# A change to a kernel

A Trainium2 kernel in raw Bass. Each change is traced through the code before it is run; then its result is given, and at the end why.

## The inputs

From the reference program:

~~~python
kernel_name = 'mk_gnn_preln_d2_gnn_r8_20d13c'
~~~

The reference program's inputs, by name, type and shape:

~~~text
x: float32 [1250, 512]
src: int32 [20000]
dst: int32 [20000]
L0_gnn_norm1_g: float32 [512]
L0_gnn_norm1_b: float32 [512]
L0_gnn_norm2_g: float32 [512]
L0_gnn_norm2_b: float32 [512]
L0_gnn_W_conv: float32 [512, 512]
L0_gnn_b_conv: float32 [512]
L0_gnn_Wq: float32 [512, 512]
L0_gnn_Wk: float32 [512, 512]
L0_gnn_Wv: float32 [512, 512]
L0_gnn_Wo: float32 [512, 512]
L0_gnn_proj: float32 [256, 64]
L1_gnn_eps: float32 []
L1_gnn_W1: float32 [512, 1024]
L1_gnn_b1: float32 [1024]
L1_gnn_g1: float32 [1024]
L1_gnn_be1: float32 [1024]
L1_gnn_W2: float32 [1024, 512]
L1_gnn_b2: float32 [512]
L1_gnn_g2: float32 [512]
L1_gnn_be2: float32 [512]
~~~

## The kernel

This version passes the check below. Parts that the changes do not touch are left out, as marked.

~~~python
from contextlib import ExitStack
import concourse.bass as bass
from concourse import mybir
F32 = mybir.dt.float32
F32R = mybir.dt.float32r
F16 = mybir.dt.float16
F8 = mybir.dt.float8e4
I32 = mybir.dt.int32
U8 = mybir.dt.uint8
ALU = mybir.AluOpType
ACT = mybir.ActivationFunctionType
AX = mybir.AxisListType
P = 128
KIB = 1024
N, D, HID, E = 1250, 512, 1024, 20000
HEADS, DH, M, MAXN = 8, 64, 256, 256
LN_EPS = BN_EPS = 1e-5
KEPS = 1e-6
T = 10
L = N // T
FB = D // P
HB = HID // P
# ... lines 23 to 36 left out
COLS = [(0, 450), (450, 400), (850, 400)]
NC = len(COLS)
# ... lines 39 to 45 left out
PARAMS = [("n1g", FB), ("n1b", FB), ("n2g", FB), ("n2b", FB), ("bc", FB),
          ("b1", HB), ("g1", HB), ("be1", HB), ("b2", FB), ("g2", FB), ("be2", FB)]
NPAR = sum(n for _, n in PARAMS)
PAR0 = {}
for _n, _k in PARAMS:
    PAR0[_n] = sum(k for _, k in PARAMS[:len(PAR0)])
SLOTS = [s.split() for s in (
    "hT0 hT1 hT2 K0 RG K1", "hT3 hT4 PT Q0", "hT5 hT6 N1 Q1", "hT7 hT8 N0 hT9 UK0", "FR P", "UQ0 V0", "MX0 V1", "QT0",
    "G0 UK1", "KV0 UQ1 R0 G1", "O0 R1 G2", "G3 R2 MX1", "QT1 R3 G4", "KV1 UK2 R4 G5", "O1 UQ2 R5 G6", "R6 G7",
# ... lines 55 to 61 stand in the diff
LAST_IN_1 = max(t for t in range(NW) if COUNT_BANK[t])
assert len(SLOTS) == NW + 1
LAST = "A31 F2 D2 A02 A12 A22 A32".split()
A1_FIRST = [(f, c) for f in (0, 1) for c in range(NC)]
A1_REST = [(f, c) for c in range(NC) for f in (2, 3)]
PAIR_BANKS = {f"UK{g}": (2, 3) for g in range(4)} | {f"{u}{g}": (4, 5) for g in range(4) for u in ("UQ", "QT")}
LONE_BANKS = {name: bank for bank, names in enumerate((
    "", "G1 G3 G5 G7 G9 A00 A20 A01 A21", "K0 N1 D1 TA0", "K1 F1 TA1", "PT Q1 WO0", "RG Q0 N0 WO1",
    "hT0 hT2 hT4 hT6 hT8 P MX0 MX1 MX2 MX3 KV0 KV1 KV2 KV3 O0 O1 O2 O3",
    "hT1 hT3 hT5 hT7 hT9 FR V0 V1 G0 G2 G4 G6 G8 D0 A10 A30 A11"))
# ... lines 72 to 74 left out
def plan_banks():
    place, used = {}, [0] * 8
    def take(name, bank):
        place[name] = (bank, used[bank])
        used[bank] += 1
    take("codes", 2)
    take("ranges", 3)
    for slot in SLOTS:
        for name in slot:
            if name in PAIR_BANKS:
                for bank in PAIR_BANKS[name]:
                    take(f"{name}.{bank % 2}", bank)
            elif name in LONE_BANKS:
                take(name, LONE_BANKS[name])
    for name, bank in zip(LAST, LAST_BANKS):
        take(name, bank)
# ... lines 91 to 93 left out
    take("x1", 7)
# ... lines 95 to 101 left out
    for b in range(HB):
        for c in range(NC):
# ... lines 104 to 112 left out
    for j, bank in enumerate(END_BANKS):
# ... lines 114 to 117 left out
OUT_TILES = [(0, 4), (4, 8), (8, 10)]
# ... lines 119 to 124 left out
PLACE = plan_banks()
class Own:
    def __init__(self, eng, sem):
        self.eng, self.sem, self.n = eng, sem, 0
    def mark(self, ins):
        self.n += 1
        ins.then_inc(self.sem, 1)
        return self.n
    def after(self, n):
        self.eng.wait_ge(self.sem, n)
    def step(self, ins):
        self.after(self.mark(ins))
def gnn_kernel(nc, x, src, dst, params, eps, w_conv, wq, wk, wv, wo, proj, w1, w2, out):
    with ExitStack() as ctx:
        sems = {}
        def sem(name):
            if name not in sems:
                sems[name] = ctx.enter_context(nc.semaphore(name))
            return sems[name]
        def place(name, shape, dt, kib):
            pad = nc.sbuf_tensor(name + "_at", [P, int(kib * KIB)], U8)
            pad.__enter__()
            it = nc.sbuf_tensor(name, shape, dt)
            t = it.__enter__()
            it.__exit__(None, None, None)
            pad.__exit__(None, None, None)
            return t
# ... lines 152 to 185 left out
        mv_f = place("mv_f", [P, HB, 2], F32, 86.84375)
        mv_row = place("mv_row", [L, T, 2], F32, 86.90625)
        bn_tmp = place("bn_tmp", [P, 2, HB], F32, 87)
        bn_s = place("bn_s", [P, HB], F32, 87.09375)
# ... lines 190 to 192 left out
        ln_s = place("ln_s", [L, T], F32, 87.25)
        ln_b = place("ln_b", [L, T], F32, 87.3125)
# ... lines 195 to 204 left out
        hh = place("hh", [L, T, D], F16, 45)
        hl = place("hl", [L, T, D], F16, 55)
        hT = place("hT", [P, FB, N], F32, 65)
        ring = place("ring", [CH, 2, G, CODES], F16, 112.75)
        S = place("S", [CH, 2, P, G], F16, 128.5)
# ... lines 210 to 215 left out
        attn = place("attn", [P, 2, D], F32, 174.25)
        attnT = place("attnT", [P, FB, MAXN], F32, 178.25)
        HR = T
        hring = place("hring", [L, HR, D], F32, 182.25)
        x_in = [place(f"x_in{n}", [L, 2, D], F32, at) for n, at in enumerate((45, 49, 53, 57, 61))]
# ... lines 221 to 227 left out
        qfT = place("qfT", [P, 2, 2, MAXN], F32, 194.25)
# ... lines 229 to 238 left out
        wC = place("wC", [P, FB, D], F32, 92)
        hn_hi = place("hn_hi", [P, 2, FB, L], F16, 132.5)
        hn_lo = place("hn_lo", [P, 2, FB, L], F16, 134.46875)
        wC_hi = place("wC_hi", [P, FB, D], F16, 100)
        wC_lo = place("wC_lo", [P, FB, D], F16, 104)
# ... lines 244 to 248 left out
        x1 = place("x1", [L, T, D], F32, 154)
# ... lines 250 to 252 left out
        sq1 = place("sq1", [P, 2, HID], F32, 138)
        w2_s = [place(f"w2_s{half}", [P, HB // 2, D], F32, at) for half, at in enumerate((112.75, 120.75))]
        w2_hi = place("w2_hi", [P, HB, D], F16, 198.25)
        w2_lo = place("w2_lo", [P, HB, D], F16, 190.25)
        sq2 = place("sq2", [P, HB // 2, D], F32, 198.25)
        ssq_w, mean_w, scale_w, undo_w = ([place(f"{kind}_w{layer}", [P, 2], F32, 85 + 0.0625 * k + 0.015625 * layer)
                                          for layer in range(2)]
# ... lines 260 to 265 stand in the diff
        ur = place("ur", [P, 2, N], F32, 74.8125)
        orr = place("orr", [P, 2, N], F32, 28)
        banks = [ctx.enter_context(nc.psum_tensor(f"bank{i}", [P, 512], F32)) for i in range(8)]
        full = [sem(f"full{i}") for i in range(8)]
        free = [sem(f"free{i}") for i in range(8)]
        def open_group(eng, name):
            bank, turn = PLACE[name]
            if turn:
                eng.wait_ge(free[bank], turn)
            return banks[bank]
        def close_group(ins, name):
            ins.then_inc(full[PLACE[name][0]], 1)
        def read_group(eng, name):
            bank, turn = PLACE[name]
            eng.wait_ge(full[bank], turn + 1)
            return banks[bank]
        def free_group(ins, name):
            ins.then_inc(free[PLACE[name][0]], 1)
# ... lines 284 to 290 left out
        def pcol(name, k=0, n=1):
            return par[:, PAR0[name] + k:PAR0[name] + k + n]
# ... lines 293 to 303 left out
        def store(eng, f, j, r):
            t0, t1 = out_tiles(f)[j]
            eng.dma_start(out_t[r, t0:t1, f * P:(f + 1) * P], x1[r, t0:t1, f * P:(f + 1) * P])\
# ... lines 307 to 310 left out
        def _(sp):
# ... lines 312 to 324 left out
            sp.wait_ge(full[PLACE["K1"][0]], PLACE["K1"][1] + 1)
            sp.dma_start(wB[:], w_t(wv)).then_inc(sem("d_wB"), 16)
            sp.wait_ge(full[PLACE["Q1"][0]], PLACE["Q1"][1] + 1)
            sp.dma_start(wA[:], w_t(wo)).then_inc(sem("d_wA"), 16)
            sp.wait_ge(full[PLACE["V1"][0]], PLACE["V1"][1] + 1)
            sp.dma_start(w1_s[1][:], w_t(w1)[:, 2:4, :]).then_inc(sem("d_w11"), 16)
            sp.wait_ge(sem("s_wcl"), 1)
            sp.wait_ge(full[PLACE["G0"][0]], PLACE["G0"][1] + 1)
# ... lines 333 to 336 left out
            sp.wait_ge(full[PLACE["WO1"][0]], PLACE["WO1"][1] + 1)
# ... lines 338 to 342 left out
            for f in range(FB):
                for n, j in enumerate(out_order(f)):
                    sp.wait_ge(sem("s_out"), 3 * f + n + 1)
# ... lines 346 to 349 left out
        def _(pool):
# ... lines 351 to 382 left out
            def row_scales(i, n, done):
                s, b = ln_s[:, i:i + n], ln_b[:, i:i + n]
                own.step(pool.tensor_tensor(s, ln_tmp[:, 0, i:i + n], minus_half[0:L, 0:n], ALU.pow))
                pool.tensor_tensor(b, ln_tmp[:, 1, i:i + n], s, ALU.mult).then_inc(done, 1)
            def inverse_root(k, done):
                pool.tensor_tensor(bn_tmp[:, 1, k:k + 1], var_eps[:, k:k + 1], minus_half[:, 0:1], ALU.pow).then_inc(done, 1)
            def batch_scales(k, n, g, b, done):
# ... lines 390 to 393 left out
                pool.tensor_tensor(t, b, bn_tmp[:, 0, k:k + n], ALU.subtract).then_inc(done, 1)
# ... lines 395 to 401 left out
            batch_scales(0, FB, pcol("n1g", 0, FB), pcol("n1b", 0, FB), sem("s_bn1"))
            pool.wait_ge(sem("s_bn1"), 1)
            factor = wscale[:, 0:1].broadcast_to([P, FB])
            pool.tensor_tensor(bn_0[:, 0, :], bn_s[:, 0:FB], factor, ALU.mult).then_inc(sem("s_bn0"), 1)
            pool.tensor_tensor(bn_0[:, 1, :], bn_t[:, 0:FB], factor, ALU.mult).then_inc(sem("s_bn0"), 1)
# ... lines 407 to 411 left out
            for f in range(FB - 1):
                pool.wait_ge(sem("s_mv2"), f + 1)
                batch_scales(f, 1, pcol("n2g", f), pcol("n2b", f), sem("s_bn2"))
            pool.wait_ge(sem("s_mv2"), FB)
            inverse_root(FB - 1, sem("s_root2"))
            def add_rows(i):
                pool.wait_ge(sem("s_hb"), i + 1)
                pool.wait_ge(sem("s_hhb"), i + 1)
                pool.tensor_tensor(x1[:, i, :], x1[:, i, :], hring1[:, i % 3, :], ALU.add).then_inc(sem("s_x1h"), 1)
            for i in range(T):
                pool.wait_ge(sem("s_mvb"), i + 1)
                row_scales(i, 1, sem("s_rsb"))
# ... lines 424 to 428 left out
            def low_agg1(order):
                nonlocal n
                for f, ci in order:
                    c0, w = COLS[ci]
                    pool.wait_ge(sem("s_agh1"), n + 1)
                    pool.tensor_tensor(agg_lo[:, f, c0:c0 + w], aggf[:, n % 4, 0:w],
                                       agg_hi[:, f, c0:c0 + w], ALU.subtract)\
# ... lines 436 to 439 left out
            def low_z(b):
                pool.wait_ge(sem("s_ah"), b + 1)
                pool.tensor_tensor(a_lo[:, b, :], zr[:, b % 2, :], a_hi[:, b, :], ALU.subtract)\
                    .then_inc(sem("s_al"), 1)
            for b in range(HB):
                pool.wait_ge(sem("s_mvz"), b + 1)
                batch_scales(b, 1, pcol("g1", b), pcol("be1", b), sem("s_bnz"))
                if b < HB - 1:
                    low_z(b)
            for f in range(FB - 1):
                pool.wait_ge(sem("s_mvu"), f + 1)
                batch_scales(f, 1, pcol("g2", f), pcol("be2", f), sem("s_bnu"))
            pool.wait_ge(sem("s_mvu"), FB)
            inverse_root(FB - 1, sem("s_rootu"))
        @block.scalar
        def _(act):
            act.wait_ge(sem("s_const"), NCONST)
            act.activation(neg_id[:], ident[:], ACT.Copy, scale=-1.0).then_inc(sem("s_negid"), 1)
            act.dma_start(par_r[:], params).then_inc(sem("d_par"), 16)
            for a in range(2):
                act.dma_start(proj_d[:, :, a * DH:(a + 1) * DH], proj.rearrange("(a p) d -> p a d", p=P))\
                   .then_inc(sem("d_par"), 16)
            act.dma_start(eps_col[:], eps.broadcast_to([P, 1])).then_inc(sem("d_par"), 16)
# ... lines 463 to 471 stand in the diff
                act.activation(hring[:, i % HR, :], x_tile(i), ACT.Relu,
                               bias=ln_b[:, i:i + 1], scale=ln_s[:, i:i + 1]).then_inc(sem("s_h"), 1)
            SCALE = float(DH) ** -0.25
            def attention(name):
                if name[:2] == "hT":
                    rows_T(int(name[2]))
                elif name == "PT":
                    ps = read_group(act, name)
                    copy(projT[:], ps[:, 0:M])
                    free_group(copy(par[:], ps[:, M:M + NPAR]), name)
                elif name[0] == "N":
                    ps = read_group(act, name)
                    free_group(copy(dg[:, int(name[1]), :], ps[0:HEADS, 0:MAXN]), name)
                elif name[0] == "V":
                    nt = int(name[1])
                    act.wait_ge(sem("s_vones"), 1)
                    ps = read_group(act, name)
                    free_group(copy(vaug[:, nt, :, 0:DH], ps[:].rearrange("p (h d) -> p h d", h=HEADS)), name)
                elif name in ("Q0", "Q1", "K0", "K1"):
                    a, f = "QK".index(name[0]), 2 * int(name[1])
                    ps = read_group(act, name)[:].rearrange("p (f n) -> p f n", f=2)
                    copy(tqk[:, a, f:f + 2, :], ps, SCALE).then_inc(sem("s_tqk"), 1)
                    free_group(act.activation(sq[:, a, f:f + 2, :], ps, ACT.Square, scale=SCALE), name)
                elif name[:2] == "MX":
                    g = int(name[2])
                    act.wait_ge(sem("s_nbk"), g + 1)
                    if g == 0:
                        act.wait_ge(full[PLACE["hT9"][0]], PLACE["hT9"][1] + 1)
                    if g >= 2:
                        act.wait_ge(full[PLACE[f"KV{g - 2}"][0]], PLACE[f"KV{g - 2}"][1] + 1)
                    for j, h in enumerate(heads_of(name)):
                        ps = read_group(act, f"UK{g}.{j}")
                        act.activation(kf[:, h % 4, 0, :], ps[:, 0:M], ACT.Exp, bias=nbk[:, h, 0:1])
                        act.activation(kf[:, h % 4, 1, :], ps[:, M:], ACT.Exp, bias=nbk[:, h, 1:2])\
                           .then_inc(sem("s_ek"), 1)
                    for j, h in enumerate(heads_of(name)):
                        act.wait_ge(sem("s_ek"), h + 1)
                        act.sem_inc(free[PLACE[f"UK{g}.{j}"][0]], 1)
                        act.activation(kf[:, h % 4], kf[:, h % 4], ACT.Identity, bias=keps[:, 0:1], scale=1.0 / 16)\
                           .then_inc(sem("s_kf"), 1)
                elif name[:2] == "UQ":
                    g = int(name[2])
                    if g:
                        act.wait_ge(full[PLACE[f"QT{g - 1}.1"][0]], PLACE[f"QT{g - 1}.1"][1] + 1)
                    else:
                        act.wait_ge(full[PLACE["hT5"][0]], PLACE["hT5"][1] + 1)
                    for j, h in enumerate(heads_of(name)):
# ... lines 519 to 524 left out
                        act.sem_inc(free[PLACE[f"UQ{g}.{j}"][0]], 1)
# ... lines 526 to 530 left out
                elif name[:2] == "QT":
                    g = int(name[2])
                    if g:
                        act.wait_ge(full[PLACE[f"O{g - 1}"][0]], PLACE[f"O{g - 1}"][1] + 1)
                    for j in range(2):
                        ps = read_group(act, f"{name}.{j}")
                        free_group(act.activation(qfT[:, j], ps[:].rearrange("p (m n) -> p m n", m=2), ACT.Identity,
                                                  bias=keps[:, 0:1], scale=1.0 / 16), f"{name}.{j}")
# ... lines 539 to 543 left out
            def normed(i):
# ... lines 545 to 547 left out
                if i == 2:
                    act.wait_ge(full[PLACE["G0"][0]], PLACE["G0"][1] + 1)
# ... lines 550 to 552 left out
                act.wait_ge(free[PLACE[f"hT{i}"][0]], PLACE[f"hT{i}"][1] + 1)
                for f in range(FB):
                    ins = act.activation(hn[:, i % 2, f, :], hT[:, f, i * L:(i + 1) * L], ACT.Identity,
                                         bias=b[:, f:f + 1], scale=s[:, f:f + 1])
# ... lines 557 to 560 left out
            def conv_weights_high():
                act.wait_ge(sem("s_wscale"), 1)
                act.activation(wC_hi[:], wC[:], ACT.Identity, scale=wscale[:, 0:1]).then_inc(sem("s_wch"), 1)
# ... lines 564 to 570 left out
            def weight_mean(layer):
                name = f"F{layer + 1}"
                ps = read_group(act, name)
                copy(mean_w[layer][:, 0:1], ps[:, 0:1], 1.0 / (D * HID)).then_inc(sem(f"s_mean_w{layer}"), 1)
                act.wait_ge(sem(f"s_mean_w{layer}"), 1)
                act.sem_inc(free[PLACE[name][0]], 1)
# ... lines 577 to 581 left out
            def conv_high(i):
                ps = read_group(act, f"G{i}")
                copy(hh[:, i, :], ps[0:L, :]).then_inc(sem("s_gh"), 1)
# ... lines 585 to 611 left out
            for t in range(len(SLOTS)):
# ... lines 613 to 617 left out
                for name in [n for n in SLOTS[t] if not late(n)] if t else ():
                    if name == "FR":
                        ps = read_group(act, name)
                        copy(wcol[:, 0:1], ps[:, 0:1], 1.0 / D).then_inc(sem("s_fr"), 1)
                        act.wait_ge(sem("s_fr"), 1)
                        act.sem_inc(free[PLACE[name][0]], 1)
# ... lines 624 to 640 left out
                if t < NW:
                    act.wait_ge(sem("s_win"), t + 1)
                    copy(at_of(AT, t), counts_of(t)).then_inc(sem("s_at"), 1)
                if "FR" in SLOTS[t]:
                    conv_weights_high()
                if t in SQ1_AT:
                    if t == SQ1_AT[0]:
                        act.wait_ge(full[PLACE["UQ3.1"][0]], PLACE["UQ3.1"][1] + 1)
# ... lines 649 to 655 left out
            act.wait_ge(full[PLACE["O3"][0]], PLACE["O3"][1] + 1)
# ... lines 657 to 661 left out
            for f in range(FB):
                act.wait_ge(sem("s_bn2"), f + 1)
                for y0, y1 in ([(0, N)], [(0, N)], [(0, L), (L, N)], Y_PIECES[1:])[f]:
                    y = hT[:, f, y0:y1]
                    act.activation(y, y, ACT.Identity, bias=bn_t[:, f:f + 1], scale=bn_s[:, f:f + 1])\
                       .then_inc(sem("s_yna"), 1)
            def rows_T1(i):
                ps = read_group(act, f"g{i}")
                if i == 0:
                    act.wait_ge(sem("s_agg_terms"), 1)
                free_group(act.activation(hT[:, :, i * L:(i + 1) * L],
                                          ps[:, 0:FB * L].rearrange("p (f l) -> p f l", f=FB),
                                          ACT.Identity, scale=agg_terms[:, 3:4]), f"g{i}")
            for i in range(T):
                act.wait_ge(sem("s_rsb"), i + 1)
                if i >= 3:
# ... lines 678 to 687 stand in the diff
            n = 0
            def high_agg1(order):
                nonlocal n
                for f, ci in order:
                    c0, w = COLS[ci]
                    act.wait_ge(sem("s_agf1"), n + 1)
                    copy(agg_hi[:, f, c0:c0 + w], aggf[:, n % 4, 0:w]).then_inc(sem("s_agh1"), 1)
# ... lines 695 to 697 left out
            def z_out(b, ci):
# ... lines 699 to 701 left out
                ps = read_group(act, f"Z{b}{ci}")
                if b == ci == 0:
                    act.wait_ge(sem("s_undo"), 1)
                ins = act.activation(zr[:, b % 2, c0:c0 + w], ps[:, 0:w], ACT.Identity, bias=pcol("b1", b),
                                     scale=undo_w[0][:, 0:1])
                free_group(ins, f"Z{b}{ci}")
            def z_norm(b):
                act.wait_ge(sem("s_bnz"), b + 1)
                for c0, w in [(0, N)] if b < HB - 1 else COLS:
                    z = zr[:, b % 2, c0:c0 + w]
                    act.activation(z, z, ACT.Relu, bias=bn_t[:, b:b + 1], scale=bn_s[:, b:b + 1])\
# ... lines 713 to 720 left out
            def u_out(f, ci):
                c0, w = COLS[ci]
                ps = read_group(act, f"U{f}{ci}")
                if f == FB - 1:
                    act.wait_ge(sem("s_end_stats"), ci + 1)
                ins = act.activation(ur[:, f % 2, c0:c0 + w], ps[:, 0:w], ACT.Identity, bias=pcol("b2", f),
                                     scale=undo_w[1][:, 0:1])
                free_group(ins, f"U{f}{ci}")
            def u_norm(f):
                act.wait_ge(sem("s_bnu"), f + 1)
                if f >= 2:
                    act.wait_ge(full[PLACE[f"out{f - 2}2"][0]], PLACE[f"out{f - 2}2"][1] + 1)
                if f == FB - 1:
                    for ci in range(NC):
                        bank, turn = PLACE[f"U{f}{ci}"]
                        act.wait_ge(free[bank], turn + 1)
                for j, (t0, t1) in enumerate(out_tiles(f)):
                    if f == FB - 1 and j in END_DVE:
                        continue
                    act.activation(orr[:, f % 2, t0 * L:t1 * L], ur[:, f % 2, t0 * L:t1 * L], ACT.Relu,
                                   bias=bn_t[:, f:f + 1], scale=bn_s[:, f:f + 1])\
# ... lines 742 to 749 left out
            for n, j in enumerate(END_ORDER):
                act.wait_ge(sem("s_out"), 3 * (FB - 1) + n + 1)
                store(act, FB - 1, j, ROWS[1])
        @block.vector
        def _(dve):
            own = Own(dve, sem("own_dve"))
# ... lines 756 to 786 left out
            dve.wait_ge(free[PLACE["ranges"][0]], PLACE["ranges"][1] + 1)
# ... lines 788 to 795 left out
            dve.sem_inc(sem("s_halves"), 1)
            dve.tensor_tensor(rng_f[:, 3:4], rng_f[:, 2:3], rng_f[:, 1:2], ALU.subtract).then_inc(sem("s_span"), 1)
            def window_rows():
                ps = read_group(dve, "RG")
                own.step(dve.tensor_copy(win_p[:], ps[0:NW, 0:4]))
                dve.sem_inc(free[PLACE["RG"][0]], 1)
# ... lines 802 to 807 left out
                dve.sem_inc(sem("s_ranges"), 1)
# ... lines 809 to 814 left out
            dve.wait_ge(free[PLACE["codes"][0]], PLACE["codes"][1] + 1)
            n_raw = [0]
            def attention(name):
                if name == "P":
# ... lines 819 to 821 left out
                    dve.wait_ge(free[PLACE[name][0]], PLACE[name][1] + 1)
                elif name[:2] == "UK":
# ... lines 824 to 827 left out
                    dve.sem_inc(sem("s_kmax"), 1)
                elif name[:2] == "MX":
# ... lines 830 to 833 left out
                    dve.sem_inc(free[PLACE[name][0]], 1)
                    dve.scalar_tensor_tensor(nbk[:, 2 * g:2 * g + 2, :], diag[:, 1, 2 * g:2 * g + 2, :], -1.0,
                                             kmaxall[:, 2 * g:2 * g + 2].unsqueeze(2).broadcast_to([P, 2, 2]),
                                             ALU.mult, ALU.subtract).then_inc(sem("s_nbk"), 1)
                elif name[:2] == "UQ":
                    for j, h in enumerate(heads_of(name)):
                        ps = read_group(dve, f"{name}.{j}")
                        own.step(dve.tensor_reduce(qmax[:, h, :], ps[:].rearrange("p (n m) -> p n m", n=2), AX.X, ALU.max))
                        dve.scalar_tensor_tensor(nbq[:, h, :], diag[:, 0, h, :], -1.0, qmax[:, h, :],
                                                 ALU.mult, ALU.subtract).then_inc(sem("s_nbq"), 1)
# ... lines 844 to 854 left out
                elif name[0] == "D":
# ... lines 856 to 860 left out
                    else:
                        dve.wait_ge(free[PLACE[name][0]], PLACE[name][1] + 1)
# ... lines 863 to 865 left out
                    if name in LAST:
                        dve.sem_inc(free[PLACE[name][0]], 1)
                elif name[:2] == "WO":
# ... lines 869 to 877 left out
                    dve.sem_inc(free[PLACE[name][0]], 1)
            n_deg = [0]
            def weight_low(layer, half):
# ... lines 881 to 884 left out
                dve.scalar_tensor_tensor(lo[:, ks, :], raw_w[half][:], scale_w[layer][:, 0:1], hi[:, ks, :],
                                         ALU.mult, ALU.subtract).then_inc(sem(f"s_w{layer + 1}l"), 1)
            def aggregate_terms():
# ... lines 888 to 894 left out
                dve.sem_inc(sem("s_agg_terms"), 1)
            def undo_terms():
# ... lines 897 to 902 left out
                dve.sem_inc(sem("s_undo"), 1)
            def feature_stats(f, ci, ap):
                return dve.bn_stats(st_f[:, f, ci, :], ap)
            def tile_stats(i):
                dve.wait_ge(free[PLACE[f"hT{i}"][0]], PLACE[f"hT{i}"][1] + 1)
                for f in range(FB):
                    own.mark(dve.bn_stats(st_1[:, f, i, :], hT[:, f, i * L:(i + 1) * L]))
            def normed_parts(i):
                dve.wait_ge(sem("s_hn"), i + 1)
                if i >= 3:
                    dve.wait_ge(full[PLACE[f"G{i - 2}"][0]], PLACE[f"G{i - 2}"][1] + 1)
                own.step(dve.tensor_copy(hn_hi[:, i % 2], hn[:, i % 2]))
                dve.tensor_tensor(hn_lo[:, i % 2], hn[:, i % 2], hn_hi[:, i % 2], ALU.subtract).then_inc(sem("s_hns"), 1)
# ... lines 916 to 929 left out
            def low_counts(t):
# ... lines 931 to 936 left out
                with dve.Else():
                    dve.wait_ge(sem("s_win"), t + 1)
                    dve.sem_inc(sem(f"s_lo{t % 2}"), 1)
# ... lines 940 to 967 left out
            def mean_rows(name):
# ... lines 969 to 975 left out
                if name in RAW:
                    dve.wait_ge(free[PLACE[name][0]], PLACE[name][1] + 1)
# ... lines 978 to 980 left out
                else:
                    ps = read_group(dve, name)
                    free_group(dve.tensor_tensor(tmp, ps[:, 0:w], rdb[:, c0:c0 + w], ALU.mult), name)
                    dve.wait_ge(free[PLACE[name][0]], PLACE[name][1] + 1)
# ... lines 985 to 1017 left out
            for t in range(NW):
# ... lines 1019 to 1030 left out
                for name in SLOTS[t - 1] if t else ():
                    if name[:2] == "hT":
                        tile_stats(int(name[2]))
                        if name == f"hT{T - 1}":
                            own.after(own.n)
                            for f in range(FB):
                                own.mark(dve.bn_aggr(mv_f[:, f, :], st_1[:, f].rearrange("p c s -> p (c s)")))
                            own.after(own.n)
                            feature_terms(0, FB).then_inc(sem("s_mv1"), 1)
                if t == SPLIT_AT:
                    dve.wait_ge(sem("s_wch"), 1)
                    dve.scalar_tensor_tensor(wC_lo[:], wC[:], wscale[:, 0:1], wC_hi[:], ALU.mult, ALU.subtract)\
# ... lines 1043 to 1046 left out
                    piece(name)
                    if name == "O3":
                        weight_low(0, 0)
            low_counts(NW - 1)
            weight_low(0, 1)
            aggregate_terms()
            for name in SLOTS[NW] + LAST:
                piece(name)
            def last_scales(k, g, b, root, done, meanwhile=lambda: None):
# ... lines 1056 to 1068 stand in the diff
                dve.tensor_tensor(hl[:, i, :], hring1[:, i % 3, :], hh[:, i, :], ALU.subtract)\
                   .then_inc(sem("s_hlb"), 1)
            for i in range(T):
                if i % 5 == 0:
                    dve.wait_ge(sem(f"d_x1{i // 5}"), 32)
                ps = read_group(dve, f"x{i}")
                ins = dve.tensor_tensor(x1[:, i, :], ps[0:L, :], x1[:, i, :], ALU.add)
                free_group(ins, f"x{i}")
                dve.wait_ge(free[PLACE[f"x{i}"][0]], PLACE[f"x{i}"][1] + 1)
# ... lines 1078 to 1084 stand in the diff
            own.after(own.n)
            for k, (f, ci) in enumerate(A1_FIRST + A1_REST):
                c0, w = COLS[ci]
                if k == 0:
                    dve.wait_ge(free[7], PLACE["g9"][1] + 1)
                ps = read_group(dve, f"B{f}{ci}")
                if k >= 4:
                    dve.wait_ge(sem("s_agl1"), k - 3)
                ins = dve.scalar_tensor_tensor(aggf[:, k % 4, 0:w], ps[:, 0:w], agg_terms[:, 1:2],
                                               hT[:, f, c0:c0 + w], ALU.mult, ALU.add).then_inc(sem("s_agf1"), 1)
                dve.wait_ge(sem("s_agf1"), k + 1)
                dve.sem_inc(free[PLACE[f"B{f}{ci}"][0]], 1)
            def z_stats(b, ci):
                c0, w = COLS[ci]
                bank, turn = PLACE[f"Z{b}{ci}"]
                dve.wait_ge(free[bank], turn + 1)
                own.mark(feature_stats(b, ci, zr[:, b % 2, c0:c0 + w]))
# ... lines 1102 to 1104 left out
            for b in range(HB):
# ... lines 1106 to 1112 left out
                own.after(own.n)
                own.step(feature_moments(b))
                feature_terms(b, 1).then_inc(sem("s_mvz"), 1)
            for ci, (c0, w) in enumerate(COLS):
# ... lines 1117 to 1119 left out
                dve.tensor_tensor(a_lo[:, HB - 1, c0:c0 + w], z, hi, ALU.subtract)\
                   .then_inc(sem("s_al_last"), 1)
            dve.wait_ge(sem("s_x1h"), T)
            def out_add(f, pieces):
                for j in pieces:
                    t0, t1 = out_tiles(f)[j]
                    ps = read_group(dve, f"out{f}{j}")
                    o = x1[:, t0:t1, f * P:(f + 1) * P]
                    u = ps[0:L, 0:(t1 - t0) * P].rearrange("p (t d) -> p t d", d=P)
                    ins = dve.scalar_tensor_tensor(o, u, 0.0, o, ALU.max, ALU.add)
                    if f == FB - 1:
                        ins.then_inc(sem("s_out"), 1)
                        continue
# ... lines 1133 to 1138 stand in the diff
                    bank, turn = PLACE[f"U{f}{ci}"]
                    if f < FB - 1:
                        dve.wait_ge(free[bank], turn + 1)
                        own.mark(feature_stats(f, ci, ur[:, f % 2, c0:c0 + w]))
                    else:
                        ps = read_group(dve, f"U{f}{ci}")[:, 0:w]
                        feature_stats(f, ci, ps).then_inc(sem("s_end_stats"), 1)
                    if f and ci and (f, ci) != (FB - 1, NC - 1):
                        out_add(f - 1, ((0, 1), (2,))[ci - 1])
                own.after(own.n)
                if f == FB - 1:
                    dve.wait_ge(sem("s_end_stats"), NC)
                own.step(feature_moments(f))
                if f < FB - 1:
                    feature_terms(f, 1).then_inc(sem("s_mvu"), 1)
                else:
                    dve.tensor_scalar(var_eps[:, f:f + 1], mv_f[:, f, 1:2], undo_w[1][:, 1:2], BN_EPS, ALU.mult, ALU.add)\
# ... lines 1156 to 1172 stand in the diff
            def mm(o, l, r, start, stop):
                return pe.matmul(o, l, r, start=start, stop=stop, skip_group_check=True)
            def keep_busy(n, ps):
                for _ in range(n):
                    mm(ps[:, 0:COLS[0][1]], ones16[:], ones16[:, 0:1].broadcast_to([P, COLS[0][1]]), True, True)
            pe.wait_ge(sem("s_ones"), 1)
            keep_busy(SPARE["start"], banks[0])
# ... lines 1180 to 1194 left out
            keep_busy(SPARE["ranges"], banks[0])
            def turn_rows(i, rows, slots, h_done, name):
                pe.wait_ge(sem(h_done), i + 1)
                ps = open_group(pe, name)
                for f in range(FB):
                    ins = pe.transpose(ps[:, f * L:(f + 1) * L], rows[:, i % slots, f * P:(f + 1) * P], ident[0:L, 0:L])
                close_group(ins, name)
# ... lines 1202 to 1209 left out
            def aggregate(kind, blocks, ci):
                c0, w = COLS[ci]
                groups = []
                for f in blocks:
                    ps, fs = open_group(pe, f"{kind}{f}{ci}"), slice(f * P, (f + 1) * P)
                    groups.append((ps[:, 0:w],
                                   [(h[:, k, fs], AT[:, k, c0:c0 + w]) for k in range(T) for h in (hh, hl)],
# ... lines 1217 to 1220 left out
            def released(name):
                bank, turn = PLACE[name]
                pe.wait_ge(free[bank], turn + 1)
# ... lines 1224 to 1226 left out
            def attention(name):
# ... lines 1228 to 1268 left out
                if name[0] == "R":
# ... lines 1270 to 1273 left out
                    mm(banks[PLACE[f"G{i}"][0]][0:L, :], neg_id[0:L, 0:L], hh[:, i, :], False, True)\
# ... lines 1275 to 1280 left out
                        pe.wait_ge(sem("s_at"), windows)
                        low_done(windows)
                        released("G9")
                    aggregate("A", (f,), ci)
                    return
                if name[:2] == "hT":
# ... lines 1287 to 1294 stand in the diff
                    ps = open_group(pe, name)
                    for a in range(2):
                        pe.transpose(ps[:, a * P:(a + 1) * P], proj_d[:, a, :], ident[:])
                    ins = pe.transpose(ps[:, M:M + NPAR], par_r[:], ident[0:NPAR, 0:NPAR])
                elif name[0] == "V":
                    nt = int(name[1])
                    pe.wait_ge(sem("d_wB"), 32)
                    ps = open_group(pe, name)
                    for k in range(FB):
                        ins = mm(ps[:], hT[:, k, nt * P:(nt + 1) * P], wB[:, k, :], k == 0, k == FB - 1)
                elif name in ("Q0", "Q1", "K0", "K1"):
# ... lines 1306 to 1308 left out
                    for j in range(2):
                        f = 2 * int(name[1]) + j
                        for k in range(FB):
                            ins = mm(ps[:, j * MAXN:(j + 1) * MAXN], w[:, k, f * P:(f + 1) * P], hT[:, k, 0:MAXN],
                                     k == 0, k == FB - 1)
                elif name[0] == "D":
# ... lines 1315 to 1324 left out
                elif name[0] == "N":
# ... lines 1326 to 1329 left out
                    for f in range(FB):
                        ins = mm(ps[0:HEADS, 0:MAXN], head_sel[:, f, :], sq[:, a, f, :], f == 0, f == FB - 1)
                elif name == "P":
# ... lines 1333 to 1432 left out
            for t in range(NW):
# ... lines 1434 to 1462 left out
                with pe.Else():
                    pe.sem_inc(sem("s_grp"), 1)
# ... lines 1465 to 1468 left out
            def agg1_rows(k):
                pe.wait_ge(sem("s_hlb"), k + 1)
                for f, ci in A1_FIRST:
                    c0, w = COLS[ci]
                    name = f"B{f}{ci}"
                    ps = open_group(pe, name) if k == 0 else banks[PLACE[name][0]]
                    fs = slice(f * P, (f + 1) * P)
                    mm(ps[:, 0:w], hh[:, k, fs], AT[:, k, c0:c0 + w], k == 0, False)
                    ins = mm(ps[:, 0:w], hl[:, k, fs], AT[:, k, c0:c0 + w], False, k == T - 1)
                    if k == T - 1:
                        close_group(ins, name)
            def agg1_extra():
                pe.wait_ge(sem("s_hlb"), T)
                with pe.If_lt(big_r, most_r):
                    for f, ci in A1_FIRST:
                        c0, w = COLS[ci]
                        fs = slice(f * P, (f + 1) * P)
                        for k in range(T):
                            for h in (hh, hl):
# ... lines 1488 to 1495 left out
            keep_busy(14, spare)
            for i in range(T):
                ps = open_group(pe, f"x{i}")
                for f in range(FB):
                    y_done(i, f)
                    ins = pe.transpose(ps[0:L, f * P:(f + 1) * P], hT[:, f, i * L:(i + 1) * L], ident[:])
# ... lines 1502 to 1508 stand in the diff
                turn_rows(i, hring1, 3, "s_hb", f"g{i}")
                if i == T - 1:
                    agg1_extra()
                agg1_rows(i)
            for ci in range(NC):
                aggregate("B", (2, 3), ci)
            pe.wait_ge(sem("s_w1l"), 2)
            for b in range(HB):
                for ci in range(NC):
# ... lines 1518 to 1525 left out
            def out_rows(f, pieces):
                for j in pieces:
                    t0, t1 = out_tiles(f)[j]
# ... lines 1529 to 1533 left out
                    for i in range(t0, t1):
                        ins = pe.transpose(ps[0:L, (i - t0) * P:(i - t0 + 1) * P],
                                           orr[:, f % 2, i * L:(i + 1) * L], ident[:])
                    close_group(ins, f"out{f}{j}")
            for f in range(FB):
                fs = slice(f * P, (f + 1) * P)
                if f == 0:
                    pe.wait_ge(sem("s_w2l"), 2)
                    for k in range(HB):
                        for ci in range(NC):
# ... lines 1544 to 1548 left out
                            ps = open_group(pe, f"U{f}{ci}") if k == 0 else banks[PLACE[f"U{f}{ci}"][0]]
# ... lines 1550 to 1588 left out
~~~

## The check

Each version is built for the chip and then run in the instruction-level simulator with its race detector on. The run must end, and the outputs must be finite and agree with the reference within bounds. A version can fail by a data race, a semaphore race, a deadlock, NaN or inf, wrong values, a read of memory that it has not written, or a refusal by the build. The simulator fills memory that was never written with NaN and refuses most reads of bytes that still belong to an earlier tile.

## Change 1, to the kernel above

~~~diff
--- before.py
+++ after.py
@@ -55,7 +55,7 @@
     "MX2 R7 G8", "QT2 R8 G9", "KV2 UK3 R9 D0", "O2 UQ3 A00", "A10", "MX3 A20", "QT3 A30 F1", "KV3 D1 A01",
     "O3 A11", "TA0 TA1 A21 WO0 WO1")]
 SQ_AT, SPLIT_AT, H_AT = 2, 6, 6
-SPARE = {"start": 20, "ranges": 5, "hT0": 3, "hT1": 3, "hT2": 4}
+SPARE = {"start": 20, "ranges": 5, "hT0": 3, "hT1": 3, "hT2": 2}
 LONE_FROM = 8
 COUNT_BANK = [t % 2 if t < LONE_FROM else 0 for t in range(NW)]
 COUNT_PREV = [max((u for u in range(t) if COUNT_BANK[u] == COUNT_BANK[t]), default=None) for t in range(NW)]
@@ -260,6 +260,7 @@
                                          for k, kind in enumerate(("ssq", "mean", "scale", "undo")))
         agg_terms = place("agg_terms", [P, 4], F32, 85.25)
         hring1 = place("hring1", [L, 3, D], F32, 146)
+        first_row = place("first_row", [L, D], F32, 152)
         a_hi = place("a_hi", [P, HB, N], F16, 8)
         a_lo = place("a_lo", [P, HB, N], F16, 45)
         zr = place("zr", [P, 2, N], F32, 65)
@@ -463,9 +464,11 @@
             def copy(o, i, scale=1.0):
                 return act.activation(o, i, ACT.Copy, scale=scale)
             def rows_T(i):
-                ps = read_group(act, f"hT{i}")
-                free_group(copy(hT[:, :, i * L:(i + 1) * L],
-                                ps[:, 0:FB * L].rearrange("p (f l) -> p f l", f=FB)), f"hT{i}")
+                ps = read_group(act, f"hT{i}")[:, 0:FB * L].rearrange("p (f l) -> p f l", f=FB)
+                first = MAXN - i * L if i == MAXN // L else 0
+                if first:
+                    copy(hT[:, :, i * L:MAXN], ps[:, :, 0:first]).then_inc(sem("s_first_rows"), 1)
+                free_group(copy(hT[:, :, i * L + first:(i + 1) * L], ps[:, :, first:]), f"hT{i}")
             def rows(i):
                 act.wait_ge(sem(f"d_x{i // 2}"), 32)
                 act.wait_ge(sem("s_rs"), i + 1)
@@ -678,10 +681,10 @@
                     act.wait_ge(sem("s_x1h"), i - 2)
                     act.wait_ge(sem("s_hlb"), i - 2)
                     act.wait_ge(full[7], PLACE[f"g{i - 3}"][1] + 1)
-                act.activation(hring1[:, i % 3, :], x1[:, i, :], ACT.Relu,
-                               bias=ln_b[:, i:i + 1], scale=ln_s[:, i:i + 1]).then_inc(sem("s_hb"), 1)
-                act.activation(hh[:, i, :], x1[:, i, :], ACT.Relu,
-                               bias=ln_b[:, i:i + 1], scale=ln_s[:, i:i + 1]).then_inc(sem("s_hhb"), 1)
+                parts = [(hring1[:, i % 3, :], "s_hb"), (hh[:, i, :], "s_hhb")]
+                for o, done in parts if i else parts[::-1]:
+                    act.activation(o, x1[:, i, :], ACT.Relu, bias=ln_b[:, i:i + 1], scale=ln_s[:, i:i + 1])\
+                       .then_inc(sem(done), 1)
                 if i:
                     rows_T1(i - 1)
             rows_T1(T - 1)
@@ -1056,13 +1059,19 @@
                 own.mark(dve.scalar_tensor_tensor(bn_tmp[:, 0, k:k + 1], mv_f[:, k, 0:1], -1.0, g, ALU.mult, ALU.mult))
                 meanwhile()
                 dve.wait_ge(root, 1)
-                own.step(dve.tensor_tensor(bn_s[:, k:k + 1], bn_tmp[:, 1, k:k + 1], g, ALU.mult))
+                own.mark(dve.tensor_tensor(bn_s[:, k:k + 1], bn_tmp[:, 1, k:k + 1], g, ALU.mult))
                 own.step(dve.scalar_tensor_tensor(bn_t[:, k:k + 1], bn_tmp[:, 1, k:k + 1], bn_tmp[:, 0, k:k + 1], b,
                                                   ALU.mult, ALU.add))
                 dve.sem_inc(done, 1)
             k, y = FB - 1, hT[:, FB - 1, 0:L]
             last_scales(k, pcol("n2g", k), pcol("n2b", k), sem("s_root2"), sem("s_bn2"))
             dve.tensor_scalar(y, y, bn_s[:, k:k + 1], bn_t[:, k:k + 1], ALU.mult, ALU.add).then_inc(sem("s_ynd"), 1)
+            def first_low():
+                dve.wait_ge(sem("s_rsb"), 1)
+                own.step(dve.tensor_scalar(first_row[:], x1[:, 0, :], ln_s[:, 0:1], ln_b[:, 0:1], ALU.mult, ALU.add))
+                dve.wait_ge(sem("s_hhb"), 1)
+                dve.scalar_tensor_tensor(hl[:, 0, :], first_row[:], 0.0, hh[:, 0, :], ALU.max, ALU.subtract)\
+                   .then_inc(sem("s_hlb"), 1)
             def low_rows(i):
                 dve.wait_ge(sem("s_hb"), i + 1)
                 dve.wait_ge(sem("s_hhb"), i + 1)
@@ -1078,7 +1087,9 @@
                 own.step(dve.bn_stats(st_row[:, i % 2, :], x1[:, i, :]))
                 own.step(dve.bn_aggr(mv_row[:, i, :], st_row[:, i % 2, :]))
                 row_terms(i).then_inc(sem("s_mvb"), 1)
-                if i:
+                if i == 1:
+                    first_low()
+                elif i:
                     low_rows(i - 1)
             low_rows(T - 1)
             undo_terms()
@@ -1133,6 +1144,17 @@
                     own.step(ins)
                     dve.sem_inc(free[PLACE[f"out{f}{j}"][0]], 1)
                     dve.sem_inc(sem("s_out"), 1)
+            def during_root():
+                f = FB - 2
+                t0, t1 = OUT_TILES[2]
+                ps = read_group(dve, f"out{f}2")
+                o = x1[:, t0:t1, f * P:(f + 1) * P]
+                u = ps[0:L, 0:(t1 - t0) * P].rearrange("p (t d) -> p t d", d=P)
+                free_group(dve.scalar_tensor_tensor(o, u, 0.0, o, ALU.max, ALU.add), f"out{f}2")
+                dve.wait_ge(full[PLACE[f"out{f - 1}2"][0]], PLACE[f"out{f - 1}2"][1] + 1)
+                for ci in range(NC):
+                    bank, turn = PLACE[f"U{FB - 1}{ci}"]
+                    dve.wait_ge(free[bank], turn + 1)
             for f in range(FB):
                 for ci in range(NC):
                     c0, w = COLS[ci]
@@ -1156,17 +1178,14 @@
                        .then_inc(sem("s_mvu"), 1)
                     own.step(dve.tensor_scalar(mv_f[:, f, 0:1], mv_f[:, f, 0:1], undo_w[1][:, 0:1], pcol("b2", f),
                                                ALU.mult, ALU.add))
-                    last_scales(f, pcol("g2", f), pcol("be2", f), sem("s_rootu"), sem("s_bnu"),
-                                lambda: out_add(f - 1, (2,)))
+                    last_scales(f, pcol("g2", f), pcol("be2", f), sem("s_rootu"), sem("s_bnu"), during_root)
             f = FB - 1
-            dve.wait_ge(full[PLACE[f"out{f - 2}2"][0]], PLACE[f"out{f - 2}2"][1] + 1)
-            for ci in range(NC):
-                bank, turn = PLACE[f"U{f}{ci}"]
-                dve.wait_ge(free[bank], turn + 1)
             for j in END_DVE:
                 t0, t1 = END_TILES[j]
                 dve.tensor_scalar(orr[:, f % 2, t0 * L:t1 * L], ur[:, f % 2, t0 * L:t1 * L], bn_s[:, f:f + 1],
                                   bn_t[:, f:f + 1], ALU.mult, ALU.add).then_inc(sem(f"s_e{j}"), 1)
+            dve.wait_ge(free[PLACE[f"out{f - 1}2"][0]], PLACE[f"out{f - 1}2"][1] + 1)
+            dve.sem_inc(sem("s_out"), 1)
             out_add(f, END_ORDER)
         @block.tensor
         def _(pe):
@@ -1287,8 +1306,9 @@
                     turn_rows(int(name[2]), hring, HR, "s_h", name)
                     return
                 if name[0] in "VQK" and name[:2] not in ("KV", "QT") and not hT_ready[0]:
-                    for i in range(3):
+                    for i in range(2):
                         released(f"hT{i}")
+                    pe.wait_ge(sem("s_first_rows"), 1)
                     hT_ready[0] = True
                 if name == "PT":
                     pe.wait_ge(sem("d_par"), 64)
@@ -1502,7 +1522,10 @@
                 close_group(ins, f"x{i}")
                 if i < 3:
                     keep_busy(6, spare)
-                if i >= 2:
+                if i == 2:
+                    agg1_rows(0)
+                    turn_rows(0, hring1, 3, "s_hb", "g0")
+                elif i > 2:
                     turn_rows(i - 2, hring1, 3, "s_hb", f"g{i - 2}")
                     agg1_rows(i - 2)
             for i in (T - 2, T - 1):
~~~

### Trace

1. The diff, in order.
- `SPARE["hT2"]` goes from 4 to 2: filler matmuls only.
- New tile `first_row` [125, 512] F32 at 152 KiB.
- `rows_T` splits the copy of tile 2 in two, with new semaphore `s_first_rows`.
- ACT's row loop writes `hh` before `hring1` when i is 0.
- `last_scales`: the `bn_s` instruction goes from `own.step` to `own.mark`.
- New `first_low` makes `hl[:, 0, :]` from x1, `ln_s` and `ln_b`; DVE's loop calls it at i == 1.
- New `during_root` replaces `out_add(f - 1, (2,))` as `meanwhile`; it takes over the waits on `out12` and `U3*`. The `s_out` increment moves after END_DVE.
- PE waits for hT0, hT1 and `s_first_rows` in place of hT0 to hT2.
- At i == 2, PE runs `agg1_rows(0)` before `turn_rows(0)`.

2. `first_row`: 512 × 4 = 2048 bytes, so 152 to 154 KiB. `hring1` takes 3 × 2 KiB from 146 and ends at 152; `x1` starts at 154. The printed neighbours fit exactly. Tiles placed in left-out lines may use those bytes earlier, but DVE writes `first_row` only after reading group x1, and PE closes that group behind its earlier work. No overlap shows in the printed lines.

3. `rows_T`: L = 125, MAXN // L = 2. For i = 0, `first` = 0 and the slice is 0:125 as before. For i = 2, `first` = 256 - 250 = 6: columns 250:256 come from ps 0:6, then 256:375 from ps 6:125. For i = 9, `first` = 0, columns 1125:1250. Does `free_group` on the second copy cover the first? Both run on ACT, whose queue the Trainium skill calls strict FIFO, and `copy(projT[:], ...)` followed by `free_group(copy(par[:], ...))` has the same shape. K, Q and V read columns 0:256, which hT0, hT1 and the six columns cover exactly, and PE waits for each. Closed.

4. ACT at i = 0: `parts[::-1]` puts `hh`/`s_hhb` first, then `hring1`/`s_hb`. Each semaphore still rises by one per row. `low_rows` and `add_rows` wait on both. The rewrite of `hring1` slot 0 at i = 3 waits for `s_x1h` 1, `s_hlb` 1 and full[7] past g0. Closed.

5. `first_low`: does the scale arrive? `row_scales` steps `s`, then marks `b` with `s_rsb`; the wait for 1 covers both. The write of `first_row` is an `own.step`, and the second instruction waits `s_hhb` 1 before reading `hh[:, 0, :]`. `s_hlb` rises once at i = 1, and rows 1 to 9 follow, total 10. Closed for its inputs.

6. Does anything overwrite `x1[:, 0, :]` while `first_low` reads it? Pool's `add_rows(0)` writes it after `s_hb` 1 and `s_hhb` 1, neither of which waits for DVE's new read. If Pool calls it only after `s_mvb` 3, DVE's step before that count orders it; if after `s_mvb` 2, nothing does. The calls are in left-out lines, so this stays open and carries no verdict.

7. PE at i = 2: x2 has closed, then `agg1_rows(0)` waits `s_hlb` 1. That needs DVE at i = 1 (groups x0 and x1, already closed), Pool's `s_rsb` 1, and ACT's first `hh`. None needs g0. ACT's `rows_T1(0)` waits for g0 only at its i = 1, after `hh[:, 0]`. No cycle. For i = 3 the order returns to turn, then aggregate.

8. `last_scales`, the printed body after the change. First `own.mark(... bn_tmp[:, 0, k:k + 1] ...)` writes bn_tmp row 0. Then `meanwhile()`, then `dve.wait_ge(root, 1)`. Then `own.mark` writes `bn_s` from bn_tmp row 1. Then `own.step` writes `bn_t`, reading bn_tmp row 1 and `bn_tmp[:, 0, k:k + 1]`. `bn_t` does not read `bn_s`, so the removed wait looks unneeded for that pair. The question is what else it closed: `step` waits for count n, which also covered the earlier mark of bn_tmp row 0.

9. Numbers for the first call, `k` = 3, `meanwhile` empty. Say own.n = c before. The bn_tmp write raises the semaphore to c + 1 and `bn_s` to c + 2, with no `own.after` between. Formerly DVE waited for c + 2 before issuing `bn_t`; now it issues `bn_t` having waited for neither. Could the root wait cover it? Pool's `inverse_root` starts on `s_mv2` reaching FB and reads `var_eps`, writing bn_tmp row 1; it never waits on `own_dve`. So `s_root2` says nothing of DVE's row 0 write.

10. Does queue order on DVE suffice? The Trainium skill's VectorE page states that the drain does not make a same-engine read-after-write safe and that a semaphore is needed by AWS's compiler; it does report that one intervening DVE op removed the stale read when measured. `bn_s` is such an op here, so stale values on silicon are unlikely, but no semaphore orders the pair. The printed kernel puts `own.step` or `own.after` between DVE producer and consumer, as `own.step(dve.bn_stats(...))` before `bn_aggr` shows.

11. Second call, `f` = 3, `meanwhile = during_root`. The old `out_add` held `own.step(ins)`, which also covered the bn_tmp mark. The new body uses `free_group` and waits full of out12 and free of U30, U31, U32. Those frees come from ACT's `u_out`, gated by `s_end_stats`, before the bn_tmp write; out12 is PE's. None implies the mark. `s_rootu` follows `s_mvu`, incremented ahead of it. The same pair is unordered here too.

12. The rest of `during_root`: the out22 add frees its bank on completion, and DVE waits for that before raising `s_out` to 9, ahead of the `out3*` increments. U3 frees need `s_end_stats` up to 3, already given. The `var_eps` chain is unchanged. No deadlock.

13. Weighing. The read of `bn_tmp[:, 0, 3:4]` by the `bn_t` instruction after an unwaited write on the same engine occurs on every schedule, first in the LayerNorm phase and again at the end. The x1 question with Pool comes later and depends on unseen lines; it would be the same class. Values would probably be right by timing, so the forecast is the race detector's report: a data race on bn_tmp.

Verdict before the run: it fails with a data race (chance of passing: 13 in 100).

### Result

The version failed with a data race.

~~~text
RaceCondition: Single-core race (core 0)
READ(bn_tmp) without proper synchronization with prior op WRITE(bn_tmp) which is DVE instruction #476, but this READ is only synchronized with DVE instructions through #475.
Prior Instruction I-7332 : DVE TensorScalarPtr out=[dt.float32@bn_tmp_set+3:[[16, 128], [1, 1]]] in=[dt.float32@mv_f_set+6:[[16, 128], [1, 1]], -1, dt.float32@par_set+11:[[56, 128], [1, 1]]] op0=AluOpType.mult reverse0=False op1=AluOpType.mult reverse1=False apply_transpose=False is_tensor_scalar_addr=False is_scalar_tensor_tensor=True is_tensor_tensor_scan=False negate_second_output=False  update:S[own_dve]++1
Current Instruction I-7335 : DVE TensorScalarPtr out=[dt.float32@bn_t_set+3:[[8, 128], [1, 1]]] in=[dt.float32@bn_tmp_set+11:[[16, 128], [1, 1]], dt.float32@bn_tmp_set+3:[[16, 128], [1, 1]], dt.float32@par_set+15:[[56, 128], [1, 1]]] op0=AluOpType.mult reverse0=False op1=AluOpType.add reverse1=False apply_transpose=False is_tensor_scalar_addr=False is_scalar_tensor_tensor=True is_tensor_tensor_scan=False negate_second_output=False  update:S[own_dve]++1
~~~

## Trying a fix

Steps 8 to 10 found it: I-7332, DVE #476, writes `bn_tmp` at +3, and I-7335 reads it synchronized only through #475, because `own.mark` on `bn_s` dropped the wait. A wait before `bn_s` covers both calls of `last_scales`; step 6's `x1` read likewise needs ordering before Pool's overwrite.

~~~diff
--- before.py
+++ after.py
@@ -419,4 +419,6 @@
                 pool.wait_ge(sem("s_hb"), i + 1)
                 pool.wait_ge(sem("s_hhb"), i + 1)
+                if i == 0:
+                    pool.wait_ge(sem("s_hlb"), 1)
                 pool.tensor_tensor(x1[:, i, :], x1[:, i, :], hring1[:, i % 3, :], ALU.add).then_inc(sem("s_x1h"), 1)
             for i in range(T):
@@ -1059,4 +1061,5 @@
                 own.mark(dve.scalar_tensor_tensor(bn_tmp[:, 0, k:k + 1], mv_f[:, k, 0:1], -1.0, g, ALU.mult, ALU.mult))
                 meanwhile()
+                own.after(own.n)
                 dve.wait_ge(root, 1)
                 own.mark(dve.tensor_tensor(bn_s[:, k:k + 1], bn_tmp[:, 1, k:k + 1], g, ALU.mult))
~~~

The new `own.after` counts the `bn_tmp` write in both calls, and `bn_s` and `bn_t` stay adjacent without a wait. Pool's wait for `s_hlb` 1 follows the stepped read of `x1[:, 0, :]`; that count needs only `s_rsb` 1, `s_hhb` 1 and groups x0 and x1, so no cycle shows. The remaining risk is a hidden fault in unseen lines, such as bytes shared with `first_row`. Passing is likelier than not. Chance of passing: 79 in 100.

The patched version passed the check.

The run confirms that the `bn_tmp` race is gone; the version was not run on a chip. `own.after(own.n)` cures it and keeps `bn_s` and `bn_t` free of a wait between them. The try's "needs ordering" for `x1` is a guess at left-out lines: Pool's call after `s_mvb` 3 would already be ordered. No run tested that hunk alone; it may add unneeded order.

## Why change 1 failed

The deciding rule behind the message: a DVE read after a DVE write needs a wait that counts the write, or an explicit drain, in between. Before the change, the `own.step` on `bn_s` supplied it, since its wait for the later count also covered the earlier mark. The Trainium skill's VectorE page agrees that the DRAIN that follows every DVE op by itself is not enough, but reports that one intervening DVE op removed the stale read when measured. The `bn_s` multiply is such an op, so harm on a chip is unclear.

The trace in hindsight. The forecast was right, by the right cause. Steps 8 and 9 decided it, and they hold. Step 11 found the same pair in the second call; the repair sits inside `last_scales`, so it covers both calls. Step 13 misplaces the first call: it makes the feature scales `bn_s` and `bn_t` for `s_bn2`, ahead of the row normalization with `ln_s` and `ln_b`, so it is not in the LayerNorm phase. The verdict does not rest on that.

Step 6 left Pool's `add_rows(0)` against the new `x1[:, 0, :]` read open, on left-out lines. The patched version adds a wait there, so its pass does not tell whether that pair was ever unordered; the one message shown names only `bn_tmp`. Step 2 also rested partly on left-out lines, and the pass shows no fault from `first_row`.

To carry over. When a DVE `own.step` becomes `own.mark`, list every earlier mark that its wait also covered, and check that each later read, write or semaphore increment that relied on one of those marks is still ordered after it, not merely the reader of the instruction changed.
